# A change to a kernel

A Trainium2 kernel in raw Bass. Each change is traced through the code before it is run; then its result is given, and at the end why.

## The inputs

The reference program's inputs, by name, type and shape:

~~~text
x: float32 [16, 256, 2048]
ctx_4096: float32 [16, 256, 2048]
L0_xattn_Wq: float32 [512, 256]
L0_xattn_Wk: float32 [512, 256]
L0_xattn_Wv: float32 [512, 256]
L0_xattn_Wo: float32 [256, 512]
L0_xattn_bo: float32 [256]
L0_xattn_g: float32 [1, 256, 1]
L0_ffn_gate_w: float32 [8, 2048]
L0_ffn_lora_A: float32 [8, 64, 2048]
L0_ffn_lora_B: float32 [8, 2048, 64]
~~~

## The kernel

This version passes the check below. Parts that the changes do not touch are left out, as marked.

~~~python
from contextlib import ExitStack
import concourse.bass as bass
from concourse import mybir
F32, F16, BF16, U32 = mybir.dt.float32, mybir.dt.float16, mybir.dt.bfloat16, mybir.dt.uint32
ALU = mybir.AluOpType
ACT = mybir.ActivationFunctionType
X = mybir.AxisListType.X
P = 128
HI, LO = 0, 1
HEADS, DH, E_N = 8, 64, 8
S_Z = 2.0**8
S_W = 2.0**6
S_C = 2.0**4
S_K = 2.0**12
S_M = 2.0**8
S_Q = 2.0**10
S_H = 2.0**5
# ... lines 18 to 27 stand in the diff
    def __init__(self, reg, off):
        self.reg, self.off = reg, off
    def at(self, per, k):
        const = self.off * per + k
        return const if self.reg is None else self.reg * per + const
    @property
    def index(self):
        return self.off if self.reg is None else self.reg + self.off
    @property
    def next(self):
        return Turn(self.reg, self.off + 1)
def build(nc, x, ctx, wqT, wkT, wvT, woT, bo, g, gateT, aT, bT, out):
    B, DIM, N = x.shape
    HID = HEADS * DH
    CC = DIM // P
    HC = HID // P
    NB = N // 512
    NT = N // P
    KTILES = HC * NB
# ... lines 47 to 52 left out
    with es:
        def sb(name, shape, dt):
            return es.enter_context(nc.sbuf_tensor(name, shape, dt))
        def sem(name):
            return es.enter_context(nc.semaphore(name))
        wq = sb("wq", [P, 2, CC, HID], F16)
        wk = sb("wk", [P, 2, CC, HID], F16)
        wv = sb("wv", [P, 2, CC, HID], F16)
# ... lines 61 to 67 stand in the diff
        ident16 = sb("ident16", [P, P], F16)
        minus1 = sb("minus1", [P, P], BF16)
        pairmask = sb("pairmask", [P, P], F32)
        experts = sb("experts", [P, E_N], F32)
        minus_half = sb("minus_half", [P, CC], F32)
        bo_c = sb("bo_c", [P, CC], F32)
        g_c = sb("g_c", [P, CC], F32)
        stage = sb("stage", [P, CC, N], F32)
        xres = sb("xres", [P, CC, N], F32)
        opnd = sb("opnd", [P, 2, CC, N], F16)
        ct_m = sb("ct_m", [P, 2 * NT * DIM], F16)
        yz = sb("yz", [P, CC, N], F32)
        zt = sb("zt", [P, 2 * 2 * 512], F16)
        kq = sb("kq", [P, 2, NT * HID], F16)
        ke = sb("ke", [P, 8, 512], F32)
# ... lines 83 to 88 left out
        qrcp = sb("qrcp", [P, 4, HEADS], F32)
# ... lines 90 to 92 left out
        mv2 = sb("mv2", [P, CC, 2], F32)
        ve1 = sb("ve1", [P, CC], F32)
# ... lines 95 to 100 stand in the diff
        whof = sb("whof", [P, CC, 8], F32)
        gd = sb("gd", [P, CC], F32)
# ... lines 103 to 105 left out
        gpick = sb("gpick", [P, CC, 2, E_N], F32)
# ... lines 107 to 112 left out
        ct = ct_m[:, :].rearrange("p (h n c) -> p h n c", h=2, n=NT)
        kc = ct_m[:, 0:2048].rearrange("p (h c d) -> p h c d", h=2, c=CC)
        bd = ct_m[:, 2048:3072].rearrange("p (h d) -> p h d", h=2)
        mm = ct_m[:, 3072:5120].rearrange("p (h j o) -> p h j o", h=2, j=HC)
        bdf = ct_m[:, 5120:6144].bitcast(F32)
        mf = ct_m[:, 6144:8192].bitcast(F32).rearrange("p (j o) -> p j o", j=HC)
# ... lines 119 to 126 stand in the diff
        w_in = [sem(f"w_in{i}") for i in range(4)]
        a_in, b_in, s_in = sem("a_in"), [sem("b_in0"), sem("b_in1")], sem("s_in")
        w_hi, w_lo = sem("w_hi"), sem("w_lo")
        consts, consts2, consts3 = sem("consts"), sem("consts2"), sem("consts3")
# ... lines 131 to 135 left out
        k_ready, k_copied = sem("k_ready"), sem("k_copied")
# ... lines 137 to 142 left out
        kc_ready, kc_hi, kc_split = sem("kc_ready"), sem("kc_hi"), sem("kc_split")
        cx_ready, bd_f, bd_hi, bd_split = sem("cx_ready"), sem("bd_f"), sem("bd_hi"), sem("bd_split")
        kr_done = sem("kr_done")
        m_ready, m_read, m_hi, m_split = sem("m_ready"), sem("m_read"), sem("m_hi"), sem("m_split")
        q_ready, q_max, q_sub, q_exp = sem("q_ready"), sem("q_max"), sem("q_sub"), sem("q_exp")
        q_sum, q_rcp, q_nrm = sem("q_sum"), sem("q_rcp"), sem("q_nrm")
        qt_ready, qt_hi, qt_done = sem("qt_ready"), sem("qt_hi"), sem("qt_done")
        out_ready, out_y, out_used = sem("out_ready"), sem("out_y"), sem("out_used")
# ... lines 151 to 155 left out
        zt_ready, zt_hi, zt_done, zt_used = sem("zt_ready"), sem("zt_hi"), sem("zt_done"), sem("zt_used")
        ha_ready, gate_step, gate_exp = sem("ha_ready"), sem("gate_step"), sem("gate_exp")
# ... lines 158 to 164 stand in the diff
            with eng.Fori(0, B - 2) as i:
                body(Turn(i, 1), Turn(i, 0), True)
            body(Turn(None, B - 1), Turn(None, B - 2), False)
            body(None, Turn(None, B - 1), False)
        WEIGHTS = [(raw_w[:, i, :], w_in[i], w) for i, w in enumerate((
            wk[:, :, :, :].rearrange("p h c n -> p h (c n)"), wq[:, :, :, :].rearrange("p h c n -> p h (c n)"),
# ... lines 171 to 183 stand in the diff
                for c in range(CC):
                    sp.dma_start(stage[:, c, :], c_v[a.index, :, c, :]).then_inc(ctx_in[c], 16)
            def load_x(a):
                for c in range(CC):
                    sp.wait_ge(ctx_split, a.at(2, c + 1))
                    sp.dma_start(stage[:, c, :], x_v[a.index, :, c, :]).then_inc(x_in[c], 16)
            load_ctx(Turn(None, 0))
            for i, w in enumerate((wkT, wqT, wvT, woT)):
# ... lines 192 to 201 stand in the diff
                        sp.wait_ge(z1_split, a.at(2, c + 1))
                        sp.dma_start(stage[:, c, :], c_v[a.next.index, :, c, :]).then_inc(ctx_in[c], 16)
                if f:
                    for c in range(CC):
                        sp.wait_ge(fin_done, f.at(8, 4 * c + 4))
                        sp.dma_start(o_v[f.index, :, c, :], xres[:, c, :]).then_inc(out_done[c], 16)
                    for c in range(CC):
                        sp.wait_ge(out_done[c], f.at(16, 16))
                else:
                    sp.wait_ge(w_lo, W_PARTS)
                if a:
                    sp.dma_start(xres[:, :, :], x_v[a.index]).then_inc(res_in, 16)
# ... lines 214 to 217 left out
        def _(pool):
            nc.gpsimd.memset(ident[:, :], 0.0).then_inc(consts, 1)
# ... lines 220 to 226 left out
            def body(a, f, more):
# ... lines 228 to 232 left out
                if a:
                    pool.wait_ge(ln1_in, a.at(3, 3))
                    nc.gpsimd.tensor_tensor(rs1[:, :], ve1[:, :], minus_half[:, :], ALU.pow).then_inc(ln1_r, 1)
                    for i in range(NT):
# ... lines 237 to 239 left out
                        nc.gpsimd.tensor_tensor(e, e, r, ALU.mult).then_inc(q_nrm, 1)
# ... lines 241 to 243 left out
            def add_x(t, nb):
                pool.wait_ge(t_done, t.at(8, 2 * nb + 2))
                cols = slice(nb * 512, nb * 512 + 512)
                nc.gpsimd.tensor_tensor(xres[:, :, cols], xres[:, :, cols], yz[:, :, cols],
                                        ALU.add).then_inc(x2_done, 1)
            turns(pool, body)
        @block.scalar
        def _(act):
            def split_ctx(a):
# ... lines 253 to 263 stand in the diff
                                     accum_out=ksum[:, j:j + 1]).then_inc(k_exp, 1)
            def kt_high(a, kg):
                act.wait_ge(kt_ready, a.at(16, kg + 1))
                j, t = kg // 4, kg % 4
                src = tp[:, kt_bank(kg), :].rearrange("p (n d) -> p n d", n=4)
                nc.scalar.activation(kt[:, HI, 4 * t:4 * t + 4, j * P:(j + 1) * P], src, ACT.Copy,
                                     scale=S_K).then_inc(kt_hi, 1)
            def row_scale(t, nb):
                act.wait_ge(ss_used, t.at(4, nb + 1))
                nc.scalar.activation(sq[:, nb, 1, :], sq[:, nb, 1, :], ACT.Ln, scale=S_N).then_inc(ln_done, 1)
                act.wait_ge(ln_done, t.at(4, nb + 1))
                nc.scalar.activation(sq[:, nb, 1, :], sq[:, nb, 1, :], ACT.Exp, scale=-0.5).then_inc(rb_ready, 1)
            def body(a, f, more):
                for i in range(KTILES if a else 0):
                    if f and i % 4 == 0 and i < 8:
                        act.wait_ge(t_done, f.at(8, 4 + i))
# ... lines 280 to 286 stand in the diff
                    if i % 2:
                        act.wait_ge(ct_ready, a.at(8, i // 2 + 1))
                        src = tp[:, 0, :].bitcast(F16).rearrange("p (h n c) -> p h n c", h=2, n=2)
                        nc.scalar.activation(ct[:, :, i - 1:i + 1, :], src, ACT.Copy).then_inc(ct_done, 1)
                    if i >= KT_LAG:
                        kt_high(a, i - KT_LAG)
                if f and not a:
# ... lines 294 to 313 stand in the diff
                if a:
                    for c in range(CC):
# ... lines 316 to 325 stand in the diff
                        nc.scalar.activation(bd[:, HI, :], bdf, ACT.Copy).then_inc(bd_hi, 1)
# ... lines 327 to 346 stand in the diff
                        act.wait_ge(out_ready, a.at(8, i + 1))
                        tile = ps[:, RING[i % 4], :]
                        nc.scalar.activation(yz[:, o, nb * 512:nb * 512 + 512], tile, ACT.Identity,
                                             bias=bo_c[:, o:o + 1], scale=DH**-0.5 / (S_M * S_Q)).then_inc(out_y, 1)
                        nc.scalar.activation(sq[:, nb, o, :], tile, ACT.Square,
# ... lines 352 to 358 stand in the diff
            def low(out_, raw, scale, high):
                return nc.vector.scalar_tensor_tensor(out=out_, in0=raw, scalar=scale, in1=high,
                                                      op0=ALU.mult, op1=ALU.subtract)
            def split_ctx(a):
# ... lines 363 to 372 stand in the diff
            nc.vector.memset(pairmask[DH:P, DH:P], 1.0).then_inc(consts3, 1)
# ... lines 374 to 381 stand in the diff
            def max_k(a, i):
                dve.wait_ge(k_copied, a.at(16, i + 1))
                nc.vector.reduce_max(kmx[:, i // 4, i % 4:i % 4 + 1], ke[:, i % 8, :], X).then_inc(kmx_done, 1)
# ... lines 385 to 388 left out
            def kt_low(a, kg):
                dve.wait_ge(kt_hi, a.at(16, kg + 1))
                j, t = kg // 4, kg % 4
                src = tp[:, kt_bank(kg), :].rearrange("p (n d) -> p n d", n=4)
                where = (slice(4 * t, 4 * t + 4), slice(j * P, (j + 1) * P))
                low(kt[:, LO, where[0], where[1]], src, S_K, kt[:, HI, where[0], where[1]]).then_inc(kt_done, 1)
            def floor_norm(t, nb):
# ... lines 396 to 398 left out
            def scale_y(t, nb):
                dve.wait_ge(rb_ready, t.at(4, nb + 1))
                for o in range(CC):
                    y = yz[:, o, nb * 512:nb * 512 + 512]
                    nc.vector.scalar_tensor_tensor(out=y, in0=y, scalar=g_c[:, o:o + 1], in1=sq[:, nb, 1, :],
                                                   op0=ALU.mult, op1=ALU.mult).then_inc(t_done, 1)
            def stats2(f, nb):
# ... lines 406 to 408 left out
            def mean_var(t, st_done, st, mv, ve, ln_in):
# ... lines 410 to 414 left out
                nc.vector.tensor_scalar(ve[:, :], mv[:, :, 1], LN_EPS, None, ALU.add).then_inc(ln_in, 1)
            def z2_rows(f, o):
                if o == 0:
                    dve.wait_ge(ln2_r, f.at(1, 1))
                nc.vector.tensor_scalar(yz[:, o, :], xres[:, o, :], mv2[:, o, 0:1], rs2[:, o:o + 1],
                                        ALU.subtract, ALU.mult).then_inc(z2_ready, 1)
            def gate(f):
                n = [0]
                def step(ins, wait=True):
                    n[0] += 1
                    ins.then_inc(gate_step, 1)
# ... lines 426 to 438 stand in the diff
                step(nc.vector.tensor_copy(whof[:, :, :], who[:, :, :]), False)
                step(nc.vector.tensor_tensor(gd[:, :], top[:, :, 1], top[:, :, 0], ALU.subtract))
                dve.wait_ge(gate_exp, f.at(1, 1))
                step(nc.vector.tensor_scalar(gs[:, :], ge[:, :], 1.0, None, ALU.add))
                step(nc.vector.reciprocal(gw[:, 0, :], gs[:, :]))
# ... lines 444 to 450 left out
                for t in range(CC):
                    nc.vector.scalar_tensor_tensor(
                        out=hw[:, t, :].rearrange("p (e r) -> p e r", e=E_N),
                        in0=ps[:, PAIR[t], :].rearrange("p (e r) -> p e r", e=E_N), scalar=S_H / (S_Z * S_W),
                        in1=gfull[:, t, :].unsqueeze(2).to_broadcast([P, E_N, DH]),
                        op0=ALU.mult, op1=ALU.mult).then_inc(hw_done, 1)
# ... lines 457 to 464 stand in the diff
                        if i >= KT_LAG:
                            kt_low(a, i - KT_LAG)
                    for what, nb in tail.get(i, []):
                        what(f, nb)
                    if f and i == 7:
                        mean_var(f, st2_done, st2, mv2, ve2, ln2_in)
# ... lines 471 to 487 stand in the diff
                    for o in range(CC):
                        nc.vector.tensor_scalar(stage[:, o, :], stage[:, o, :], mv1[:, o, 0:1], rs1[:, o:o + 1],
                                                ALU.subtract, ALU.mult).then_inc(z1_f, 1)
                    for o in range(CC):
                        dve.wait_ge(z1_hi, a.at(2, o + 1))
                        low(opnd[:, LO, o, :], stage[:, o, :], S_Z, opnd[:, HI, o, :]).then_inc(z1_split, 1)
                    dve.wait_ge(k_exp, a.at(4, 4))
# ... lines 495 to 517 stand in the diff
                            dve.wait_ge(q_nrm, a.at(16, i - 3))
                        nc.vector.reduce_sum(qsum[:, i % 4, :], ke[:, i % 8, :].rearrange("p (h d) -> p h d", h=HEADS),
# ... lines 520 to 560 stand in the diff
                    if nb >= 1:
                        floor_norm(a, nb - 1)
                    if nb >= 2:
                        scale_y(a, nb - 2)
            turns(dve, body)
        @block.tensor
        def _(pe):
            def mac3(acc, l_hi, l_lo, r_hi, r_lo, first, last):
# ... lines 569 to 575 stand in the diff
                                 start=True, stop=True).then_inc(ss_ready, 1)
            def kt_blocks(a, kg):
# ... lines 578 to 580 left out
                for q in range(4):
                    n = 4 * t + q
                    last = nc.tensor.transpose(tp[:, kt_bank(kg), q * P:(q + 1) * P],
                                               kraw[:, j % 2, n * P:(n + 1) * P], ident[:, :])
                last.then_inc(kt_ready, 1)
            def body(a, f, more):
# ... lines 587 to 592 stand in the diff
                    elif f:
                        pe.wait_ge(out_used, f.at(8, 5 + i))
                    acc = ps[:, RING[i % 4], :]
                    for c in range(CC):
                        last = mac3(acc, wk[:, HI, c, j * P:(j + 1) * P], wk[:, LO, c, j * P:(j + 1) * P],
                                    opnd[:, HI, c, nb * 512:nb * 512 + 512], opnd[:, LO, c, nb * 512:nb * 512 + 512],
                                    c == 0, c == CC - 1)
                    last.then_inc(k_ready, 1)
# ... lines 601 to 603 left out
                    if i % 2:
# ... lines 605 to 610 left out
                        for h in range(2):
                            for q in range(2):
                                for c in range(CC):
                                    n = 2 * m + q
                                    last = nc.tensor.transpose(dst[:, h, q, c * P:(c + 1) * P],
                                                               opnd[:, h, c, n * P:(n + 1) * P], ident16[:, :])
                        last.then_inc(ct_ready, 1)
# ... lines 618 to 627 left out
                def z2_blocks(gr):
                    for q in range(2):
                        for t in range(CC):
                            n = 2 * gr + q
                            last = nc.tensor.transpose(tp[:, 1, (q * CC + t) * P:(q * CC + t + 1) * P],
                                                       yz[:, t, n * P:(n + 1) * P], ident[:, :])
                    last.then_inc(zt_ready, 1)
# ... lines 635 to 639 left out
                for gr in range(GROUPS):
                    if a and 9 + gr < KTILES:
                        if gr == 0:
                            pe.wait_ge(ct_done, a.at(8, 8))
                        else:
                            pe.wait_ge(kt_done, a.at(16, 9 + gr))
                        kt_blocks(a, 9 + gr)
                    if not f:
                        continue
                    pe.wait_ge(zt_done, f.at(8, gr + 1))
                    if gr + 1 < GROUPS:
# ... lines 651 to 659 stand in the diff
                            if gr == 0 and q == 0:
                                pe.wait_ge(ss_used, f.at(4, 3 + t))
# ... lines 662 to 679 stand in the diff
                    pe.wait_ge(k_copied, a.at(16, 16))
                    pe.wait_ge(ct_done, a.at(8, 8))
                    pe.wait_ge(kt_done, a.at(16, 16))
                    for n in range(NT):
                        for c in range(CC):
                            last = mac3(ps[:, KC_BANK[c], :], ct[:, HI, n, c * P:(c + 1) * P],
                                        ct[:, LO, n, c * P:(c + 1) * P], kt[:, HI, n, :], kt[:, LO, n, :],
# ... lines 687 to 769 stand in the diff
                    for j in range(HC):
                        last = mac3(ps[:, RING[i % 4], :], mm[:, HI, j, o * P:(o + 1) * P], mm[:, LO, j, o * P:(o + 1) * P],
                                    qn[:, HI, j, nb * 512:nb * 512 + 512], qn[:, LO, j, nb * 512:nb * 512 + 512],
                                    j == 0, j == HC - 1)
                    last.then_inc(out_ready, 1)
                    if o == 1 and nb:
                        if nb == 3:
# ... lines 777 to 788 stand in the diff
           L0_ffn_gate_w, L0_ffn_lora_A, L0_ffn_lora_B):
# ... lines 790 to 817 left out
~~~

## The check

Each version is built for the chip and then run in the instruction-level simulator with its race detector on. The run must end, and the outputs must be finite and agree with the reference within bounds. A version can fail by a data race, a semaphore race, a deadlock, NaN or inf, wrong values, a read of memory that it has not written, or a refusal by the build. The simulator fills memory that was never written with NaN and refuses most reads of bytes that still belong to an earlier tile. The race detector takes semaphore waits and drains, with what follows from them, as order. Queue order serves between TensorE's matmuls and transposes, except in the row-tile case below; on another engine it does not order a compute instruction's write after an earlier compute instruction's read, whatever the distance. It also counts as data races, when nothing orders them, two engines on one PSUM bank and 32-partition quadrant, reads included; two matmuls from different row tiles of one tiling mode into one bank and quadrant; and two Pool instructions in which different Q7 cores both read or both write the same 16 partitions, the cores being counted from each operand's start partition. A wait on an engine's compute instruction covers its earlier compute instructions. Most reads of SBUF or PSUM bytes last written under another tensor's name are refused, padding included.

## Change 1, to the kernel above

~~~diff
--- before.py
+++ after.py
@@ -18,10 +18,12 @@
 S_N = 2.0**20
 LN_EPS = 1e-5
 NORM_FLOOR = 1e-12
-RING = [3, 0, 4, 5]
+RING = [5, 0, 4, 3]
+Q_RING = [3, 0, 4]
 PAIR = [1, 2]
-GATE_BANK = 3
+GATE_BANK = RING[1]
 KC_BANK = [4, 5]
+M_BANK = 5
 KT_LAG = 7
 Q_LAG = 4
 class Turn:
@@ -61,7 +63,7 @@
         wo = sb("wo", [P, 2, HC, DIM], F16)
         wa = sb("wa", [P, 2, NT, HID], F16)
         wb = sb("wb", [P, 2, HC, N], F16)
-        wg = sb("wg", [P, 2, NT, E_N], F16)
+        wg = sb("wg", [P, NT, 2 * E_N], F16)
         wg_raw = sb("wg_raw", [P, NT, E_N], F32)
         ones = sb("ones", [P, P], F32)
         ident = sb("ident", [P, P], F32)
@@ -95,6 +97,7 @@
         ve2 = sb("ve2", [P, CC], F32)
         rs1 = sb("rs1", [P, CC], F32)
         rs2 = sb("rs2", [P, CC], F32)
+        lgp = sb("lgp", [P, CC, 2 * E_N], F32)
         lg = sb("lg", [P, CC, E_N], F32)
         top = sb("top", [P, CC, 8], F32)
         who = sb("who", [P, CC, 8], U32)
@@ -119,8 +122,8 @@
         z2t = zt[:, :].rearrange("p (s h n t) -> p s h n t", s=2, h=2, n=2)
         hwt = zt[:, :].rearrange("p (h j t) -> p h j t", h=2, j=HC)
         hw = yz[:, 0, 0:CC * HID].rearrange("p (t d) -> p t d", t=CC)
-        raw_w = ct_m[:, :].bitcast(F32).rearrange("p (w n) -> p w n", w=4)
-        raw_a = kq[:, :, :].rearrange("p h n -> p (h n)").bitcast(F32)
+        raw_w = wa[:, HI, :, :].rearrange("p n d -> p (n d)").bitcast(F32).rearrange("p (w n) -> p w n", w=4)
+        raw_a = wb[:, :, :, :].rearrange("p h j n -> p (h j n)").bitcast(F32)
         raw_b = [yz[:, :, :].rearrange("p c n -> p (c n)"), xres[:, :, :].rearrange("p c n -> p (c n)")]
         ps = es.enter_context(nc.psum_tensor("ps", [P, 6, 512], F32))
         tp = es.enter_context(nc.psum_tensor("tp", [P, 2, 512], F32))
@@ -158,7 +161,7 @@
         gate_read, hw_done = sem("gate_read"), sem("hw_done")
         ht_ready, ht_hi, ht_done = sem("ht_ready"), sem("ht_hi"), sem("ht_done")
         y_ready, fin_done = sem("y_ready"), sem("fin_done")
-        G_STEPS = 14
+        G_STEPS = 15
         block = es.enter_context(nc.Block())
         def turns(eng, body):
             body(Turn(None, 0), None, True)
@@ -171,13 +174,13 @@
             wv[:, :, :, :].rearrange("p h c n -> p h (c n)"), wo[:, :, :, :].rearrange("p h c n -> p h (c n)")))]
         wa_f = wa[:, :, :, :].rearrange("p h c n -> p h (c n)")
         wb_f = wb[:, :, :, :].rearrange("p h c n -> p h (c n)")
-        WEIGHTS.append((wg_raw[:, :, :].rearrange("p c n -> p (c n)"), s_in, wg[:, :, :, :].rearrange("p h c n -> p h (c n)")))
+        WEIGHTS.append((wg_raw[:, :, :], s_in, wg[:, :, :].rearrange("p c (h e) -> p h c e", h=2)))
         for i in range(4):
             WEIGHTS.append((raw_a[:, i * 2048:(i + 1) * 2048], a_in, wa_f[:, :, i * 2048:(i + 1) * 2048]))
         for i in range(4):
             WEIGHTS.append((raw_b[i // 2][:, (i % 2) * 2048:(i % 2 + 1) * 2048], b_in[i // 2],
                             wb_f[:, :, i * 2048:(i + 1) * 2048]))
-        W_PARTS = len(WEIGHTS)
+        W_PARTS, A_PART, B_PARTS = len(WEIGHTS), 5, 4
         @block.sync
         def _(sp):
             def load_ctx(a):
@@ -192,10 +195,10 @@
                 sp.dma_start(raw_w[:, i, :], w).then_inc(w_in[i], 16)
             for dst, src in ((wg_raw[:, :, :], gateT), (bo_c[:, :], bo), (g_c[:, :], g)):
                 sp.dma_start(dst, src).then_inc(s_in, 16)
+            load_x(Turn(None, 0))
             sp.dma_start(raw_a, aT).then_inc(a_in, 16)
             for i in range(2):
                 sp.dma_start(raw_b[i], bT[:, i * 4096:(i + 1) * 4096]).then_inc(b_in[i], 16)
-            load_x(Turn(None, 0))
             def body(a, f, more):
                 if more:
                     for c in range(CC):
@@ -253,11 +256,17 @@
                 for c in range(CC):
                     act.wait_ge(ctx_in[c], a.at(16, 16))
                     nc.scalar.activation(opnd[:, HI, c, :], stage[:, c, :], ACT.Copy, scale=S_C).then_inc(ctx_hi, 1)
+            def split_weight(i):
+                raw, landed, parts = WEIGHTS[i]
+                act.wait_ge(landed, 48 if landed is s_in else 16)
+                if i == A_PART:
+                    act.wait_ge(w_lo, A_PART - 1)
+                if i >= W_PARTS - B_PARTS:
+                    act.wait_ge(w_lo, W_PARTS - B_PARTS)
+                nc.scalar.activation(parts[:, HI, :], raw, ACT.Copy, scale=S_W).then_inc(w_hi, 1)
+            nc.scalar.preload_act_table_set("natural_log_exp_and_others")
             split_ctx(Turn(None, 0))
-            for i, (raw, landed, parts) in enumerate(WEIGHTS):
-                act.wait_ge(landed, 48 if landed is s_in else 16)
-                nc.scalar.activation(parts[:, HI, :], raw, ACT.Copy, scale=S_W).then_inc(w_hi, 1)
-            act.wait_ge(w_lo, W_PARTS)
+            split_weight(0)
             def exp_k(a, j):
                 act.wait_ge(k_max, a.at(4, j + 1))
                 nc.scalar.activation(kraw[:, j % 2, :], kraw[:, j % 2, :], ACT.Exp, bias=nkm[:, j:j + 1],
@@ -280,7 +289,7 @@
                     act.wait_ge(k_ready, a.at(16, i + 1))
                     nc.scalar.activation(ke[:, i % 8, :], ps[:, RING[i % 4], :], ACT.Copy,
                                          scale=1.0 / (S_C * S_W)).then_inc(k_copied, 1)
-                    if f and i == 1:
+                    if f and i == 2:
                         row_scale(f, 3)
                     if i % 4 == 1 and i > 4:
                         exp_k(a, i // 4 - 1)
@@ -294,20 +303,26 @@
                     row_scale(f, 3)
                 if a:
                     exp_k(a, 3)
+                if not f:
+                    for i in range(1, A_PART):
+                        split_weight(i)
                 for gr in range(GROUPS):
-                    if a and 9 + gr < KTILES:
-                        kt_high(a, 9 + gr)
                     if f:
                         act.wait_ge(zt_ready, f.at(8, gr + 1))
                         if gr >= 2:
                             act.wait_ge(zt_used, f.at(GROUPS - 1, gr - 1))
                         nc.scalar.activation(z2t[:, gr % 2, HI, :, :], tp[:, 1, :].rearrange("p (n t) -> p n t", n=2),
                                              ACT.Copy, scale=S_Z).then_inc(zt_hi, 1)
+                    if a and 9 + gr < KTILES:
+                        kt_high(a, 9 + gr)
                 if a:
                     act.wait_ge(ct_ready, a.at(8, 8))
                     for c in range(CC):
                         act.wait_ge(z1_f, a.at(2, c + 1))
                         nc.scalar.activation(opnd[:, HI, c, :], stage[:, c, :], ACT.Copy, scale=S_Z).then_inc(z1_hi, 1)
+                if not f:
+                    for i in range(A_PART, W_PARTS - B_PARTS):
+                        split_weight(i)
                 if f:
                     act.wait_ge(gate_step, f.at(G_STEPS, G_DIFF))
                     nc.scalar.activation(ge[:, :], gd[:, :], ACT.Exp).then_inc(gate_exp, 1)
@@ -316,10 +331,15 @@
                         act.wait_ge(kc_ready, a.at(2, c + 1))
                         nc.scalar.activation(kc[:, HI, c, :], ps[:, KC_BANK[c], :], ACT.Copy,
                                              scale=1.0 / (S_K * S_C)).then_inc(kc_hi, 1)
+                if f:
+                    for t in range(CC):
+                        act.wait_ge(ht_ready, f.at(2, t + 1))
+                        nc.scalar.activation(hwt[:, HI, :, t * P:(t + 1) * P],
+                                             tp[:, t, :].rearrange("p (j n) -> p j n", j=HC), ACT.Copy).then_inc(ht_hi, 1)
                 for s in range(1, NT + Q_LAG if a else 0):
                     if s <= NT:
                         act.wait_ge(q_sub, a.at(16, s))
-                        nc.scalar.activation(ke[:, (s - 1) % 8, :], ps[:, RING[(s - 1) % 4], :], ACT.Exp,
+                        nc.scalar.activation(ke[:, (s - 1) % 8, :], ps[:, Q_RING[(s - 1) % 3], :], ACT.Exp,
                                              scale=1.0 / (S_Z * S_W)).then_inc(q_exp, 1)
                     if s == BD_AT:
                         act.wait_ge(bd_f, a.at(1, 1))
@@ -327,20 +347,19 @@
                     if s == M_AT:
                         act.wait_ge(m_read, a.at(4, 4))
                         nc.scalar.activation(mm[:, HI, :, :], mf, ACT.Copy).then_inc(m_hi, 1)
+                    if not f and 1 <= s <= B_PARTS:
+                        split_weight(W_PARTS - B_PARTS + s - 1)
                     if s >= Q_LAG:
                         i = s - Q_LAG
                         act.wait_ge(qt_ready, a.at(16, i + 1))
                         nc.scalar.activation(qn[:, HI, :, i * P:(i + 1) * P],
                                              tp[:, i % 2, :].rearrange("p (j n) -> p j n", j=HC),
                                              ACT.Copy, scale=S_Q).then_inc(qt_hi, 1)
-                if f:
-                    for t in range(CC):
-                        act.wait_ge(ht_ready, f.at(2, t + 1))
-                        nc.scalar.activation(hwt[:, HI, :, t * P:(t + 1) * P],
-                                             tp[:, t, :].rearrange("p (j n) -> p j n", j=HC), ACT.Copy).then_inc(ht_hi, 1)
-                if more:
-                    act.wait_ge(q_ready, a.at(16, 16))
-                    split_ctx(a.next)
+                    if more and s == NT + 1:
+                        act.wait_ge(q_ready, a.at(16, 16))
+                        split_ctx(a.next)
+                if not f:
+                    act.wait_ge(w_lo, W_PARTS)
                 for nb in range(NB if a else 0):
                     for o in range(CC):
                         i = nb * CC + o
@@ -352,7 +371,7 @@
                                              bias=bo_c[:, o:o + 1], scale=DH**-0.5 / (S_M * S_Q)).then_inc(out_used, 1)
                     if nb:
                         row_scale(a, nb - 1)
-            G_DIFF = 6
+            G_DIFF = 7
             turns(act, body)
         @block.vector
         def _(dve):
@@ -363,10 +382,12 @@
                 for c in range(CC):
                     dve.wait_ge(ctx_hi, a.at(2, c + 1))
                     low(opnd[:, LO, c, :], stage[:, c, :], S_C, opnd[:, HI, c, :]).then_inc(ctx_split, 1)
-            split_ctx(Turn(None, 0))
-            for i, (raw, landed, parts) in enumerate(WEIGHTS):
+            def split_weight(i):
+                raw, _, parts = WEIGHTS[i]
                 dve.wait_ge(w_hi, i + 1)
                 low(parts[:, LO, :], raw, S_W, parts[:, HI, :]).then_inc(w_lo, 1)
+            split_ctx(Turn(None, 0))
+            split_weight(0)
             nc.vector.memset(pairmask[:, :], 0.0).then_inc(consts3, 1)
             dve.wait_ge(consts3, 1)
             nc.vector.memset(pairmask[0:DH, 0:DH], 1.0).then_inc(consts3, 1)
@@ -374,8 +395,7 @@
             dve.wait_ge(consts, 12)
             nc.vector.tensor_copy(ident16[:, :], ident[:, :]).then_inc(consts2, 1)
             nc.vector.tensor_scalar(minus1[:, :], ident[:, :], -1.0, None, ALU.mult).then_inc(consts2, 1)
-            nc.vector.tensor_scalar(g_c[:, :], g_c[:, :], DIM**0.5 * S_N**0.5, None, ALU.mult).then_inc(consts2, 1)
-            dve.wait_ge(consts2, 3)
+            dve.wait_ge(consts2, 2)
             dve.wait_ge(consts3, 3)
             def carry():
                 nc.vector.memset(carrier[:, :], 0.0)
@@ -426,13 +446,14 @@
                     if wait:
                         dve.wait_ge(gate_step, f.at(G_STEPS, n[0]))
                 dve.wait_ge(ha_ready, f.at(1, 1))
-                nc.vector.tensor_scalar(lg[:, :, :], ps[:, GATE_BANK, 0:CC * E_N].rearrange("p (t e) -> p t e", t=CC),
+                nc.vector.tensor_scalar(lgp[:, :, :], ps[:, GATE_BANK, 0:CC * 2 * E_N].rearrange("p (t e) -> p t e", t=CC),
                                         1.0 / (S_Z * S_W), None, ALU.mult).then_inc(gate_read, 1)
                 dve.wait_ge(gate_read, f.at(1, 1))
+                step(nc.vector.tensor_tensor(lg[:, :, :], lgp[:, :, 0:E_N], lgp[:, :, E_N:2 * E_N], ALU.add))
                 carry()
                 step(nc.vector.max(top[:, 0, :], lg[:, 0, :]), False)
                 step(nc.vector.max(top[:, 1, :], lg[:, 1, :]), False)
-                dve.wait_ge(gate_step, f.at(G_STEPS, 2))
+                dve.wait_ge(gate_step, f.at(G_STEPS, 3))
                 carry()
                 step(nc.vector.max_index(who[:, 0, :], top[:, 0, :], lg[:, 0, :]), False)
                 step(nc.vector.max_index(who[:, 1, :], top[:, 1, :], lg[:, 1, :]))
@@ -457,8 +478,8 @@
             def body(a, f, more):
                 tail = {}
                 if f:
-                    tail = {0: [(scale_y, 2)], 1: [(floor_norm, 3), (stats2, 0)], 2: [(scale_y, 3)],
-                            3: [(stats2, 1)], 4: [(stats2, 2)], 6: [(stats2, 3)]}
+                    tail = {0: [(scale_y, 2)], 1: [(floor_norm, 3), (stats2, 0)], 2: [(stats2, 1)],
+                            3: [(scale_y, 3)], 4: [(stats2, 2)], 6: [(stats2, 3)]}
                 for i in range(KTILES):
                     if a:
                         max_k(a, i)
@@ -471,17 +492,23 @@
                     if f and i in (9, 10):
                         z2_rows(f, i - 9)
                 for gr in range(GROUPS):
-                    if a and 9 + gr < KTILES:
-                        kt_low(a, 9 + gr)
                     if f:
                         dve.wait_ge(zt_hi, f.at(8, gr + 1))
                         low(z2t[:, gr % 2, LO, :, :], tp[:, 1, :].rearrange("p (n t) -> p n t", n=2), S_Z,
                             z2t[:, gr % 2, HI, :, :]).then_inc(zt_done, 1)
+                    if a and 9 + gr < KTILES:
+                        kt_low(a, 9 + gr)
                     if a:
                         o, nb = gr // NB, gr % NB
                         if nb == 0:
                             dve.wait_ge(x_in[o], a.at(16, 16))
                         nc.vector.bn_stats(st1[:, o, nb, :], stage[:, o, nb * 512:nb * 512 + 512]).then_inc(st1_done, 1)
+                if not f:
+                    for i in range(1, A_PART):
+                        split_weight(i)
+                    dve.wait_ge(s_in, 48)
+                    nc.vector.tensor_scalar(g_c[:, :], g_c[:, :], DIM**0.5 * S_N**0.5, None, ALU.mult).then_inc(consts2, 1)
+                    dve.wait_ge(consts2, 3)
                 if a:
                     mean_var(a, st1_done, st1, mv1, ve1, ln1_in)
                     dve.wait_ge(ln1_r, a.at(1, 1))
@@ -495,23 +522,31 @@
                     nc.vector.reciprocal(krcp[:, :], ksum[:, :]).then_inc(kr_done, 1)
                 if f:
                     gate(f)
+                else:
+                    for i in range(A_PART, W_PARTS - B_PARTS):
+                        split_weight(i)
                 if a:
                     for c in range(CC):
                         dve.wait_ge(kc_hi, a.at(2, c + 1))
                         low(kc[:, LO, c, :], ps[:, KC_BANK[c], :], 1.0 / (S_K * S_C), kc[:, HI, c, :]).then_inc(kc_split, 1)
-                for s in range(NT + Q_LAG + 1 if a else 0):
-                    if s >= Q_LAG + 1:
+                if f:
+                    for t in range(CC):
+                        dve.wait_ge(ht_hi, f.at(2, t + 1))
+                        low(hwt[:, LO, :, t * P:(t + 1) * P], tp[:, t, :].rearrange("p (j n) -> p j n", j=HC), 1.0,
+                            hwt[:, HI, :, t * P:(t + 1) * P]).then_inc(ht_done, 1)
+                for s in range(NT + Q_LAG + 1):
+                    if a and s >= Q_LAG + 1:
                         i = s - Q_LAG - 1
                         dve.wait_ge(qt_hi, a.at(16, i + 1))
                         cols = slice(i * P, (i + 1) * P)
                         low(qn[:, LO, :, cols], tp[:, i % 2, :].rearrange("p (j n) -> p j n", j=HC), S_Q,
                             qn[:, HI, :, cols]).then_inc(qt_done, 1)
-                    if s < NT:
+                    if a and s < NT:
                         dve.wait_ge(q_ready, a.at(16, s + 1))
                         nc.vector.reduce_max(qmx[:, s % 4, :],
-                                             ps[:, RING[s % 4], :].rearrange("p (h d) -> p h d", h=HEADS),
+                                             ps[:, Q_RING[s % 3], :].rearrange("p (h d) -> p h d", h=HEADS),
                                              X).then_inc(q_max, 1)
-                    if 1 <= s <= NT:
+                    if a and 1 <= s <= NT:
                         i = s - 1
                         dve.wait_ge(q_exp, a.at(16, i + 1))
                         if i >= 4:
@@ -520,41 +555,37 @@
                                              X).then_inc(q_sum, 1)
                         dve.wait_ge(q_sum, a.at(16, i + 1))
                         nc.vector.reciprocal(qrcp[:, i % 4, :], qsum[:, i % 4, :]).then_inc(q_rcp, 1)
-                    if s == BD_AT - 1:
+                    if a and s == CX_AT + 1:
                         dve.wait_ge(cx_ready, a.at(1, 1))
                         nc.vector.scalar_tensor_tensor(
                             out=bdf.rearrange("p (j d) -> p j d", j=HC),
-                            in0=ps[:, PAIR[0], :].rearrange("p (j d) -> p j d", j=HC), scalar=1.0 / S_W,
+                            in0=ps[:, M_BANK, :].rearrange("p (j d) -> p j d", j=HC), scalar=1.0 / S_W,
                             in1=pairmask[:, :].unsqueeze(1).to_broadcast([P, HC, P]),
                             op0=ALU.mult, op1=ALU.mult).then_inc(bd_f, 1)
-                    if s == BD_AT:
+                    if a and s == BD_AT:
                         dve.wait_ge(bd_hi, a.at(1, 1))
                         nc.vector.tensor_tensor(bd[:, LO, :], bdf, bd[:, HI, :], ALU.subtract).then_inc(bd_split, 1)
-                    if s == M_AT - 1:
+                    if a and s in (MM_AT[0] + 1, MM_AT[1] + 1):
+                        half = MM_AT.index(s - 1)
                         dve.wait_ge(kr_done, a.at(1, 1))
-                        for j in range(HC):
-                            if j % 2 == 0:
-                                dve.wait_ge(m_ready, a.at(2, j // 2 + 1))
-                            nc.vector.tensor_scalar(mf[:, j, :], ps[:, PAIR[1 - j // 2], (j % 2) * DIM:(j % 2 + 1) * DIM],
+                        dve.wait_ge(m_ready, a.at(2, half + 1))
+                        for j in (2 * half, 2 * half + 1):
+                            nc.vector.tensor_scalar(mf[:, j, :], ps[:, M_BANK, (j % 2) * DIM:(j % 2 + 1) * DIM],
                                                     krcp[:, j:j + 1], S_M / S_W, ALU.mult, ALU.mult).then_inc(m_read, 1)
-                    if s == M_AT:
+                    if a and s == M_AT:
                         dve.wait_ge(m_hi, a.at(1, 1))
                         nc.vector.tensor_tensor(mm[:, LO, :, :], mf, mm[:, HI, :, :], ALU.subtract).then_inc(m_split, 1)
-                if f:
-                    for t in range(CC):
-                        dve.wait_ge(ht_hi, f.at(2, t + 1))
-                        low(hwt[:, LO, :, t * P:(t + 1) * P], tp[:, t, :].rearrange("p (j n) -> p j n", j=HC), 1.0,
-                            hwt[:, HI, :, t * P:(t + 1) * P]).then_inc(ht_done, 1)
-                    for u in range(8):
+                    if not f and 1 <= s <= B_PARTS:
+                        split_weight(W_PARTS - B_PARTS + s - 1)
+                    if f and s >= Y_AT + 2 and (s - Y_AT) % 2 == 0 and s < Y_AT + 18:
+                        u = (s - Y_AT) // 2 - 1
                         t, nb = u // NB, u % NB
                         dve.wait_ge(y_ready, f.at(8, u + 1))
                         acc = xres[:, t, nb * 512:nb * 512 + 512]
                         nc.vector.scalar_tensor_tensor(out=acc, in0=ps[:, PAIR[u % 2], :], scalar=1.0 / (S_H * S_W),
                                                        in1=acc, op0=ALU.mult, op1=ALU.add).then_inc(fin_done, 1)
-                        if u == 3 and more:
-                            split_ctx(a.next)
-                elif more:
-                    split_ctx(a.next)
+                    if more and s == NT + 2:
+                        split_ctx(a.next)
                 for nb in range(NB if a else 0):
                     dve.wait_ge(out_used, a.at(8, 2 * nb + 2))
                     nc.vector.tensor_tensor(sq[:, nb, 0, :], sq[:, nb, 0, :], sq[:, nb, 1, :], ALU.add).then_inc(sqs_ready, 1)
@@ -569,7 +600,7 @@
                 nc.tensor.matmul(acc, l_hi, r_hi, start=first, stop=False)
                 nc.tensor.matmul(acc, l_hi, r_lo, start=False, stop=False)
                 return nc.tensor.matmul(acc, l_lo, r_hi, start=False, stop=last)
-            pe.wait_ge(consts2, 3)
+            pe.wait_ge(consts2, 2)
             def norms(t, nb):
                 pe.wait_ge(sqs_ready, t.at(4, nb + 1))
                 nc.tensor.matmul(ps[:, PAIR[nb % 2], :], ones[:, :], sq[:, nb, 0, :],
@@ -587,6 +618,8 @@
                 for i in range(KTILES if a else 0):
                     j, nb = i // NB, i % NB
                     if i == 0:
+                        if not f:
+                            pe.wait_ge(w_lo, 1)
                         pe.wait_ge(ctx_split, a.at(2, 2))
                     if i >= 4:
                         pe.wait_ge(k_copied, a.at(16, i - 3))
@@ -651,9 +684,9 @@
                         z2_blocks(gr + 1)
                     if gr == 0:
                         if a:
-                            pe.wait_ge(k_copied, a.at(16, 13))
+                            pe.wait_ge(k_copied, a.at(16, 14))
                         else:
-                            pe.wait_ge(out_used, f.at(8, 5))
+                            pe.wait_ge(out_used, f.at(8, 6))
                     for q in range(2):
                         n = 2 * gr + q
                         for t in range(CC):
@@ -662,18 +695,14 @@
                             z_hi = z2t[:, gr % 2, HI, q, t * P:(t + 1) * P]
                             z_lo = z2t[:, gr % 2, LO, q, t * P:(t + 1) * P]
                             ranks = ps[:, PAIR[t], :]
-                            logits = ps[:, GATE_BANK, t * E_N:(t + 1) * E_N]
+                            logits = ps[:, GATE_BANK, t * 2 * E_N:(t + 1) * 2 * E_N]
                             first, final = n == 0, n == NT - 1
                             nc.tensor.matmul(ranks, z_hi, wa[:, HI, n, :], start=first, stop=False)
                             nc.tensor.matmul(ranks, z_hi, wa[:, LO, n, :], start=False, stop=False)
-                            nc.tensor.matmul(logits, z_hi, wg[:, HI, n, :], start=first and t == 0, stop=False,
-                                             skip_group_check=True)
-                            nc.tensor.matmul(logits, z_hi, wg[:, LO, n, :], start=False, stop=False,
+                            nc.tensor.matmul(logits, z_hi, wg[:, n, :], start=first and t == 0, stop=False,
                                              skip_group_check=True)
                             nc.tensor.matmul(ranks, z_lo, wa[:, HI, n, :], start=False, stop=final)
-                            nc.tensor.matmul(logits, z_lo, wg[:, HI, n, :], start=False, stop=False,
-                                             skip_group_check=True)
-                            last = nc.tensor.matmul(logits, z_lo, wg[:, LO, n, :], start=False, stop=final,
+                            last = nc.tensor.matmul(logits, z_lo, wg[:, n, :], start=False, stop=final,
                                                     skip_group_check=True)
                     last.then_inc(ha_ready if gr == GROUPS - 1 else zt_used, 1)
                 if a:
@@ -687,83 +716,90 @@
                                         n == 0, n == NT - 1)
                             if n == NT - 1:
                                 last.then_inc(kc_ready, 1)
-                for s in range(NT + Q_LAG if a else 0):
-                    if s < NT:
+                if f:
+                    for t in range(CC):
+                        pe.wait_ge(hw_done, f.at(2, t + 1))
+                        for j in range(HC):
+                            last = nc.tensor.transpose(tp[:, t, j * P:(j + 1) * P], hw[:, t, j * P:(j + 1) * P],
+                                                       ident[:, :])
+                        last.then_inc(ht_ready, 1)
+                for s in range(NT + Q_LAG):
+                    if a and s < NT:
                         if s == 0:
+                            if not f:
+                                pe.wait_ge(w_lo, 4)
                             pe.wait_ge(z1_split, a.at(2, 2))
-                            if f:
-                                pe.wait_ge(gate_read, f.at(1, 1))
-                        elif s in (2, 3):
-                            pe.wait_ge(kc_split, a.at(2, s - 1))
-                        elif s >= 4:
-                            pe.wait_ge(q_exp, a.at(16, s - 3))
+                        elif s == 1 and f:
+                            pe.wait_ge(gate_read, f.at(1, 1))
+                        elif s == 2:
+                            pe.wait_ge(kc_split, a.at(2, 1))
+                        elif s >= 3:
+                            pe.wait_ge(q_exp, a.at(16, s - 2))
                         for c in range(CC):
-                            last = mac3(ps[:, RING[s % 4], :], opnd[:, HI, c, s * P:(s + 1) * P],
+                            last = mac3(ps[:, Q_RING[s % 3], :], opnd[:, HI, c, s * P:(s + 1) * P],
                                         opnd[:, LO, c, s * P:(s + 1) * P], wq[:, HI, c, :], wq[:, LO, c, :],
                                         c == 0, c == CC - 1)
                         last.then_inc(q_ready, 1)
-                    if 1 <= s <= NT:
+                    if a and 1 <= s <= NT:
                         i = s - 1
                         pe.wait_ge(q_max, a.at(16, i + 1))
-                        nc.tensor.matmul(ps[:, RING[i % 4], :].rearrange("p (h d) -> p h d", h=HEADS), minus1[:, :],
+                        nc.tensor.matmul(ps[:, Q_RING[i % 3], :].rearrange("p (h d) -> p h d", h=HEADS), minus1[:, :],
                                          qmx[:, i % 4, :].unsqueeze(2).to_broadcast([P, HEADS, DH]),
                                          start=False, stop=True, skip_group_check=True).then_inc(q_sub, 1)
-                    if s == CX_AT:
-                        if f:
-                            pe.wait_ge(hw_done, f.at(2, 1))
+                    if a and s == CX_AT:
+                        pe.wait_ge(kc_split, a.at(2, 2))
                         for j in range(HC):
                             two = slice(j * P, (j + 1) * P)
                             for c in range(CC):
-                                last = mac3(ps[:, PAIR[0], two], wv[:, HI, c, two], wv[:, LO, c, two],
+                                last = mac3(ps[:, M_BANK, two], wv[:, HI, c, two], wv[:, LO, c, two],
                                             kc[:, HI, c, two], kc[:, LO, c, two], c == 0, c == CC - 1)
                         last.then_inc(cx_ready, 1)
-                    if s == MM_AT:
-                        if f:
-                            pe.wait_ge(hw_done, f.at(2, 2))
-                        pe.wait_ge(bd_split, a.at(1, 1))
-                        for j in range(HC):
+                    if a and s in MM_AT:
+                        half = MM_AT.index(s)
+                        if half:
+                            pe.wait_ge(m_read, a.at(4, 2))
+                        else:
+                            pe.wait_ge(bd_split, a.at(1, 1))
+                        for j in (2 * half, 2 * half + 1):
                             two = slice(j * P, (j + 1) * P)
-                            last = mac3(ps[:, PAIR[1 - j // 2], (j % 2) * DIM:(j % 2 + 1) * DIM],
+                            last = mac3(ps[:, M_BANK, (j % 2) * DIM:(j % 2 + 1) * DIM],
                                         bd[:, HI, two], bd[:, LO, two], wo[:, HI, j, :], wo[:, LO, j, :], True, True)
-                            if j % 2:
-                                last.then_inc(m_ready, 1)
-                    if s >= Q_LAG:
+                        last.then_inc(m_ready, 1)
+                    if a and s >= Q_LAG:
                         i = s - Q_LAG
                         pe.wait_ge(q_nrm, a.at(16, i + 1))
                         if i >= 2:
                             pe.wait_ge(qt_done, a.at(16, i - 1))
+                        elif f:
+                            pe.wait_ge(ht_done, f.at(2, i + 1))
                         for j in range(HC):
                             last = nc.tensor.transpose(tp[:, i % 2, j * P:(j + 1) * P],
                                                        ke[:, i % 8, j * P:(j + 1) * P], ident[:, :])
                         last.then_inc(qt_ready, 1)
-                if f:
-                    for t in range(CC):
-                        pe.wait_ge(hw_done, f.at(2, t + 1))
-                        if a:
-                            pe.wait_ge(qt_done, a.at(16, 15 + t))
-                        for j in range(HC):
-                            last = nc.tensor.transpose(tp[:, t, j * P:(j + 1) * P], hw[:, t, j * P:(j + 1) * P],
-                                                       ident[:, :])
-                        last.then_inc(ht_ready, 1)
-                    for u in range(8):
+                    if f and Y_AT <= s < Y_AT + 16:
+                        u, half = (s - Y_AT) // 2, (s - Y_AT) % 2
                         t, nb = u // NB, u % NB
-                        if u == 0 and a:
-                            pe.wait_ge(m_read, a.at(4, 4))
-                        if nb == 0:
-                            pe.wait_ge(ht_done, f.at(2, t + 1))
-                        if u >= 2:
-                            pe.wait_ge(fin_done, f.at(8, u - 1))
-                        for j in range(HC):
+                        if half == 0:
+                            if nb == 0:
+                                pe.wait_ge(ht_done, f.at(2, t + 1))
+                            if u >= 2:
+                                pe.wait_ge(fin_done, f.at(8, u - 1))
+                        for j in (2 * half, 2 * half + 1):
                             last = mac3(ps[:, PAIR[u % 2], :], hwt[:, HI, j, t * P:(t + 1) * P],
                                         hwt[:, LO, j, t * P:(t + 1) * P], wb[:, HI, j, nb * 512:nb * 512 + 512],
                                         wb[:, LO, j, nb * 512:nb * 512 + 512], j == 0, j == HC - 1)
-                        last.then_inc(y_ready, 1)
+                        if half:
+                            last.then_inc(y_ready, 1)
+                if not f:
+                    pe.wait_ge(w_lo, W_PARTS)
                 for i in range(8 if a else 0):
                     nb, o = i // CC, i % CC
                     if i == 0:
                         pe.wait_ge(qt_done, a.at(16, 16))
                         pe.wait_ge(m_split, a.at(1, 1))
-                    if i < 4:
+                    if i == 0:
+                        pe.wait_ge(m_read, a.at(4, 4))
+                    elif i < 4:
                         pe.wait_ge(q_exp, a.at(16, 13 + i))
                     else:
                         pe.wait_ge(out_used, a.at(8, i - 3))
@@ -777,12 +813,9 @@
                             pe.wait_ge(ss_used, a.at(4, 1))
                         elif f:
                             pe.wait_ge(fin_done, f.at(8, 6 + nb))
-                        elif nb == 1:
-                            pe.wait_ge(m_read, a.at(4, 4))
                         norms(a, nb - 1)
-            pe.wait_ge(w_lo, W_PARTS)
             turns(pe, body)
-CX_AT, BD_AT, MM_AT, M_AT = 5, 7, 8, 10
+CX_AT, BD_AT, MM_AT, M_AT, Y_AT = 2, 4, (5, 7), 9, 1
 def kt_bank(kg):
     return (kg + KT_LAG) % 2 if kg < 9 else 0
 def kernel(x, ctx_4096, L0_xattn_Wq, L0_xattn_Wk, L0_xattn_Wv, L0_xattn_Wo, L0_xattn_bo, L0_xattn_g,
~~~

### Trace

1. Hunks in order.
- Banks: RING [5,0,4,3], Q_RING [3,0,4], GATE_BANK 0, M_BANK 5.
- `wg` becomes [P,16,16]; new `lgp`; `raw_w` moves into `wa` HI, `raw_a` into `wb`.
- G_STEPS 15, G_DIFF 7; `load_x` goes before the `raw_a` DMA.
- ACT and DVE split weights in pieces; a table preload is added.
- `row_scale(f,3)` moves to i=2, with the `tail` reordered.
- In the group loop, z2 goes before kt.
- hwt precedes the q loop; `split_ctx` moves to s=17 (ACT) and 18 (DVE).
- PE: new `w_lo` waits, two-wide logits, M work in bank 5, y blocks inside the q loop, new out-ring waits.
- Stage constants CX 2, BD 4, MM (5,7), M 9, Y 1.

2. Staging sizes. With CC=2, HC=4, NT=16, `wa` HI holds 16*512 fp16 = 16384 B, which is 4096 fp32 or 4 x 1024, matching each weight. `wb` holds 2*4*2048 fp16 = 8192 fp32, matching A. Both are views of the same tensor, so no name changes hands. `lgp` adds 128 B; the full total cannot be formed.

3. Can A's parts overwrite raw weights still being read? Parts are 0..3 raw_w, 4 gate, 5..8 A, 9..12 B. ACT at 5 does `act.wait_ge(w_lo, A_PART - 1)` = 4, after DVE's fourth low, which itself followed ACT's fourth read. At 9 it waits `w_lo` 9, so A's raw bytes in `wb` are finished. DVE's LO writes follow `w_hi` of the same part. Closed.

4. Does anyone use weights or B's staging early? PE waits 1 before wk and 4 before wq, wv, wo. wa, wb and wg are used only with `f`, after PE's wait on 13. B sits in yz and xres: ACT waits 13 before writing yz, and sync waits 13 before the xres DMA. DVE waits `s_in` 48 before g_c; ACT did so at part 4, before bo_c. PE's `consts2` 2 covers ident16 and minus1, and DVE's earlier consts wait.

5. First-turn deadlock? ACT splits 1..4 without needing `w_lo`; DVE finishes groups, which need only x and kt, then lows 1..4 before z1_f. ACT's wait of 4 comes after z1_f. DVE lows 5..8 before kc low. At s=1..4 both run parts 9..12, ACT after q_exp(s), DVE after waiting for it. Sync needs only `ctx_split` before raw_a. No cycle.

6. wg and gate. The view "p c (h e) -> p h c e" puts hi in columns 0..7 and lo in 8..15. z_hi and z_lo each multiply both, and lgp's halves are added, giving the former four products. One start at n=0, t=0 clears bank 0; t=1 overwrites clear bits, as the Trainium skill's page "PSUM — Partial Sum Buffer" states for `first_mm`. Bank 0's K tiles are 1,5,9,13, hence `k_copied` 14; its last out tile is 5, hence `out_used` 6. The steps before the exp are lg, two max, two index, copy, gd = 7 = G_DIFF; max_index waits 3. `lgp` is read after `gate_read`, and the add's own step wait orders its output.

7. Tail. DVE i=1 floor_norm 3, ACT i=2 row_scale 3, DVE i=3 scale_y 3, ACT i=4 waits t_done 8. stats2(1) at i=2 needs x2_done from t_done 4, met in the out phase by the pattern `scale_y(a, nb - 2)`. ACT copies tile 3 before DVE's i=3 needs it. Closed.

8. Groups. PE gr=0 issues kt 9, awaits zt_done 1; ACT and DVE supply z2 first, then kt. PE gr=1 waits kt_done 10, from DVE gr=0. gr=7: ACT waits zt_used 6, from PE gr=5. Banks tp0 and tp1 stay apart.

9. hw path. PE reaches hw transposes after kc, having waited kt_done 16 (tp0) and zt_done 8 (tp1). DVE runs gate before kc low; ACT runs gate exp, kc high, then ht high. None waits backwards. q transposes 0 and 1 wait ht_done 1 and 2 before reusing tp.

10. Q ring. s=0 uses bank 3, free by k_copied 16. s=1 uses bank 0, guarded by `gate_read`. s=2 uses bank 4, guarded by kc_split 1. s=3 reuses bank 3 after q_exp 1; s=15 reuses bank 3 (tile 12) after q_exp 13. DVE's max read precedes q_sub and hence the exp. The three-deep ring closes.

11. Bank 5. cx at s=2 waits kc_split 2. DVE s=3 reads it; ACT s=4 gives bd_hi, DVE s=4 bd_split, PE s=5 writes half 0. DVE s=6 makes m_read 2; PE s=7 writes half 1; DVE s=8 makes 4; ACT s=9 m_hi; DVE s=9 m_split. Each wait refers to an earlier or same stage whose source comes first: DVE s=3 awaits q_exp 3, which needs q_max 3 from DVE s=2. No cycle.

12. y blocks. Unit u is at PE s=1+2u, 2+2u; DVE reads at s=3+2u, last s=17 <19. PE's u=2 at s=5 waits fin_done 1 from DVE s=3. PAIR's ranks were read before hw_done 2. norms(0) waits fin_done 7 (u=6, PAIR[0]); norms(1) waits 8. On turn 0 nothing used PAIR. Without `a`, DVE and PE loops still run to the needed stages. hwt is next overwritten only after a later PE `zt_ready`.

13. Out ring: bank 5 waits m_read 4; bank 0's last q tile 13 gives q_exp 14; bank 4's tile 14 gives 15; bank 3's tile 15 gives 16. `13 + i` for i=1,2,3 gives exactly these. All three match.

14. split_ctx: ACT s=17 waits q_ready 16, DVE s=18 waits ctx_hi. DVE s=17 needs qt_hi 13 from ACT s=16; ACT s=18 needs qt_ready 15, whose PE wait is qt_done 13 from DVE s=17. The ctx DMA was issued after z1_split. No stall.

15. Operands: the lg add has two SBUF inputs with start partition 0. `preload_act_table_set` names a set that the Trainium skill's "ScalarE: Activation LUTs" says holds exp and ln; the Trainium skill does not say how the builder treats the call. Lines 444-450 of the gate are left out and unjudged.

16. Weighing: no printed line leaves an access open. The riskiest is bank 5, shared by K, kc, cx, M and out; `pe.wait_ge(kc_split, a.at(2, 2))`, the m_read 2 wait and the m_read 4 wait are among the waits that close it. The forecast is a pass.

Verdict before the run: it passes the check (chance of passing: 85 in 100).

### Result

The version passed the check.

## Why change 1 passed

A near version failed with a data race:

~~~text
RaceCondition: Single-core race (core 0)
READ(g_c) without proper synchronization with prior op WRITE(g_c) that updates s_in to 48, but this READ only waited on s_in >= 0. The prior op is SDMA packets on HWDGE queue of SP (qSPDynamicHW) engines 0,1,2,3,4,5,6,7,8,9,10,11,12,13,14,15 (#8 on engine 0).
Prior Instruction I-60 :  SP DMACopy out=[dt.float32@g_c_set:[[2, 128], [1, 2]]] in=[dt.float32@in_g_set:[[2, 128], [1, 2]]] queue=qSPDynamicHW mode=Copy oob_is_err=True cce_op=AluOpType.bypass single_packet=False ant_dge_precooked=True  update:S[s_in]+=16
[cut]
~~~

From that version to this one (the hunks that bear on the fault; 8 others are left out):

~~~diff
--- before.py
+++ after.py
@@ -357,4 +359,6 @@
                         act.wait_ge(q_ready, a.at(16, 16))
                         split_ctx(a.next)
+                if not f:
+                    act.wait_ge(w_lo, W_PARTS)
                 for nb in range(NB if a else 0):
                     for o in range(CC):
@@ -392,6 +396,5 @@
             nc.vector.tensor_copy(ident16[:, :], ident[:, :]).then_inc(consts2, 1)
             nc.vector.tensor_scalar(minus1[:, :], ident[:, :], -1.0, None, ALU.mult).then_inc(consts2, 1)
-            nc.vector.tensor_scalar(g_c[:, :], g_c[:, :], DIM**0.5 * S_N**0.5, None, ALU.mult).then_inc(consts2, 1)
-            dve.wait_ge(consts2, 3)
+            dve.wait_ge(consts2, 2)
             dve.wait_ge(consts3, 3)
             def carry():
@@ -518,5 +524,5 @@
                     gate(f)
                 else:
-                    for i in range(5, W_PARTS - B_PARTS):
+                    for i in range(A_PART, W_PARTS - B_PARTS):
                         split_weight(i)
                 if a:
~~~

The place closest to breaking is the scaling of `g_c`. The DMA into it is one of three that raise `s_in`, and the vector engine rewrites it in place. Before change 1 the scaling stood after the full weight loop on that queue. That loop waited `w_hi` for every part, and the scalar engine had waited `s_in` 48 before the gate part, so the wait carried over.

Change 1 leaves only `split_weight(0)` ahead of the early constants, and part 0 waits on `w_in`. The near version kept the scaling there. The message says that the read of `g_c` "only waited on s_in >= 0" against the write that brings `s_in` to 48.

This version moves the scaling behind `split_weight` 1 to 4 and puts `dve.wait_ge(s_in, 48)` directly before it. `dve.wait_ge(consts2, 3)` orders the result before `scale_y`. The tensor engine reads only `ident16` and `minus1` of that set, so its count drops to 2.

The deciding rule is the Trainium skill's DMA page and the message together: data has landed only at the full count. Three DMAs share the semaphore, so the full count is 48. Of the other differing lines printed, `act.wait_ge(w_lo, W_PARTS)` guards the B staging in `yz` before the scalar engine writes there; what its absence alone does is not run. The `A_PART` line only names the former 5.

On a chip. No chip run of this version is shown, and a pass in the simulator leaves that open.

The trace in hindsight. Step 4 decided it: "DVE waits `s_in` 48 before g_c" is the line whose place the near version's run shows to matter. Step 3's account of `raw_w` in `wa` and `raw_a` in `wb` holds on recount: `w_lo` 4 before part 5, `w_lo` 9 before part 9.

Step 7's phrase that stats2(1) "needs x2_done from t_done 4, met in the out phase" also holds on recount. In that phase `scale_y(a, nb - 2)` runs for nb 2 and 3, giving blocks 0 and 1, which is `t_done` 4.

Steps 7 and 15 rest partly on left-out lines, the bodies of `stats2` and the gate. The pass settles, for the simulator, the preload call and the bank 5 hand-overs.

To carry over. When a change moves or splits a block of waits on a start-up path, check each constant that a DMA fills and the same queue later rewrites: a wait for the full count of every DMA on that semaphore, if it still comes before the rewrite, directly or carried over from another engine, orders the two.
